# A change to a kernel

A Trainium2 kernel in raw Bass. Each change is traced through the code before it is run; then its result is given, and at the end why.

## The inputs

From the reference program:

~~~python
kernel_name = 'mk_vit_tower_postln_d1_tok_img1024_r4_bcb6dd'
~~~

The reference program's inputs, by name, type and shape:

~~~text
x: float32 [16, 3, 96, 96]
L0_tok_W: float32 [256, 768]
L0_tok_b: float32 [256]
L0_tok_cls_token: float32 [1, 1, 256]
L0_tok_pos_embedding: float32 [1, 37, 256]
L0_attn_ln1_g: float32 [256]
L0_attn_ln1_b: float32 [256]
L0_attn_ln2_g: float32 [256]
L0_attn_ln2_b: float32 [256]
L0_attn_q_U: float32 [256, 16, 48]
L0_attn_q_V: float32 [16, 48, 16]
L0_attn_q_b: float32 [16, 16]
L0_attn_k_U: float32 [256, 16, 48]
L0_attn_k_V: float32 [16, 48, 16]
L0_attn_k_b: float32 [16, 16]
L0_attn_v_U: float32 [256, 16, 48]
L0_attn_v_V: float32 [16, 48, 16]
L0_attn_v_b: float32 [16, 16]
L0_attn_out_U: float32 [256, 192]
L0_attn_out_V: float32 [192, 256]
L0_attn_out_b: float32 [256]
L0_attn_fc1_U: float32 [256, 128]
L0_attn_fc1_V: float32 [128, 1024]
L0_attn_fc1_b: float32 [1024]
L0_attn_fc2_U: float32 [1024, 128]
L0_attn_fc2_V: float32 [128, 256]
L0_attn_fc2_b: float32 [256]
L0_ffn_gate_w: float32 [15, 256]
L0_ffn_fc1_w: float32 [15, 512, 256]
L0_ffn_fc1_b: float32 [15, 512]
L0_ffn_geglu_mult: float32 [15, 256]
L0_ffn_fc2_w: float32 [15, 256, 256]
L0_ffn_fc2_b: float32 [15, 256]
L0_ffn_s_fc1_w: float32 [1024, 256]
L0_ffn_s_fc1_b: float32 [1024]
L0_ffn_s_geglu_mult: float32 [512]
L0_ffn_s_fc2_w: float32 [256, 512]
L0_ffn_s_fc2_b: float32 [256]
~~~

## The kernel

This version passes the check below. Parts that the changes do not touch are left out, as marked.

~~~python
from contextlib import ExitStack
import numpy as np
import concourse.bass as bass
from concourse import mybir
F32 = mybir.dt.float32
BF16 = mybir.dt.bfloat16
I32 = mybir.dt.int32
U32 = mybir.dt.uint32
ACT = mybir.ActivationFunctionType
ALU = mybir.AluOpType
AX = mybir.AxisListType
P = 128
B, CH, IMG, PATCH = 16, 3, 96, 16
NPATCH = (IMG // PATCH) ** 2
S = NPATCH + 1
T = B * S
# ... lines 17 to 20 left out
D = 256
DC = D // P
KP = CH * PATCH * PATCH // P
EC = 256 + B * NPATCH
# ... lines 25 to 34 left out
E, TOPK, F, FS = 15, 3, 256, 512
NS = FS // F
NE = NS + E
FC = F // P
W1C, W2C = DC * 2 * F, FC * D
WC = W1C + W2C
# ... lines 41 to 48 left out
TT = 5
# ... lines 50 to 57 left out
SUM_BANK = (6, 7, 5, 4, 3)
WARMS = 9
# ... lines 60 to 69 stand in the diff
NSUM = (T + SUMS - 1) // SUMS
SUM_LAST = T - (NSUM - 1) * SUMS
YC = PC * (TT - 1)
# ... lines 73 to 81 stand in the diff
ROWS_AHEAD = 4
LESS_TO = (3, 6, 9, E)
# ... lines 84 to 86 left out
def _col(n):
    global _v
    _v += n
    return _v - n
C_TOKB, C_POS, C_CLS = _col(DC), _col(DC * S), _col(DC)
C_LN1G, C_LN1B, C_LN2G, C_LN2B = _col(DC), _col(DC), _col(DC), _col(DC)
C_QB, C_KB, C_VB = _col(DC), _col(DC), _col(DC)
C_FC1B, C_RES = _col(FIC), _col(2 * DC)
NVEC = _v
_v = 0
# ... lines 97 to 103 stand in the diff
C_TILE_TM = _col(NT)
C_COL = _col(TOPK * TT)
NRTE = _v
def vit_tower_kernel(nc, embed, vecs, csts, vrows, ut, out_u, out_v, fc1_u, fc1_v, fc2_u, fc2_v,
                     gate, shared, experts, mults, bias1, rtes, b2, out, comb_dram, x_dram, y_dram):
    ctx = ExitStack()
    with ctx:
        def sb(name, shape, dt=F32):
            return ctx.enter_context(nc.sbuf_tensor(name, shape, dt))
        def sem(name):
            return ctx.enter_context(nc.semaphore(name))
# ... lines 115 to 117 left out
        pt_mem, tw_mem = emb_mem[:, 0:KP * B * NPATCH], emb_mem[:, KP * B * NPATCH:KP * EC]
# ... lines 119 to 137 left out
        wres = sb("wres", [P, E * WC])
# ... lines 139 to 153 left out
        fac_mem = sb("fac_mem", [P, ROWS_AHEAD * 2 * F])
# ... lines 155 to 200 left out
        mult = sb("mult", [P, E * FC])
        rte = sb("rte", [P, NRTE])
        tri_bf = sb("tri_bf", [P, P], BF16)
        ones_bf = sb("ones_bf", [P, P], BF16)
# ... lines 205 to 212 stand in the diff
        picked = sb("picked", [P, 2, TOPK * TT])
        pick_i = sb("pick_i", [P, TOPK * TT], I32)
        within_i = sb("within_i", [P, TOPK * TT], I32)
        low_bits = sb("low_bits", [P, TOPK * TT], I32)
        tm_t = sb("tm_t", [P, TOPK * TT])
# ... lines 218 to 225 stand in the diff
        stats = sb("stats", [P, TT, 6])
        moments = sb("moments", [P, TT, 2])
        dev = sb("dev", [P, 3, TT])
        hm = pt_mem[:, 0:FIC * HT].rearrange("p (f t) -> p f t", f=FIC)
# ... lines 230 to 235 left out
        hot_tile = hot_mem[:, TOPK * TT * 4 * NT:TOPK * TT * 5 * NT].rearrange("p (q i) -> p q i", q=TOPK * TT)
        mix_at = NXG * D + WC
        mix_end = mix_at + PC * (TT - 1) * SUMS
        mix = emb_mem[0:KS, mix_at:mix_end].rearrange("p (j t s) -> p j t s", j=PC, t=TT - 1)
# ... lines 240 to 246 stand in the diff
        xT = cT_mem[:, 0:2 * D].rearrange("p (a c s) -> p a c s", a=2, c=DC)
        aT = cT_mem[:, 2 * D:4 * D].rearrange("p (a f s) -> p a f s", a=2, f=FC)
        gel_r = h1_mem[:, 0:2 * F].rearrange("p (a f) -> p a f", a=2)
        a_r = fac_mem[:, 0:NAR * F].rearrange("p (a f) -> p a f", a=NAR)
        rows_st = ln_mem[:, 0:TT * D].rearrange("p (t d) -> p t d", t=TT)
        ys = ln_mem[:, TT * D:(TT + NYS) * D].rearrange("p (i d) -> p i d", i=NYS)
        f2u_mem = f2u[:, :, :].rearrange("p f r -> p (f r)")
        h3_mem = h3[:, :, :].rearrange("p c t -> p (c t)")
# ... lines 255 to 271 stand in the diff
        ld_mlp = sem("ld_mlp")
        ld_sh = [sem(f"ld_sh{e}") for e in range(NS)]
        ld_w = [sem(f"ld_w{j}") for j in range(EARLY // 2)]
# ... lines 275 to 281 stand in the diff
        emb_mm, emb_done = sem("emb_mm"), sem("emb_done")
# ... lines 283 to 299 left out
        xr_mm, xr_out = sem("xr_mm"), sem("xr_out")
# ... lines 301 to 307 stand in the diff
        fin_mm, fin_st, fin, fin_sd, fin_rs, fin_out = (
# ... lines 309 to 347 left out
        def less_first(pool, e):
# ... lines 349 to 351 left out
            for c in range(DC):
                nc.gpsimd.tensor_tensor(w1(e, c), w1(e, c), row, ALU.subtract).then_inc(less_done, 1)
        def all_scaled(eng):
            eng.wait_ge(scaled, FC * (NS + MULT_POOL))
            eng.wait_ge(scaled_a, FC * (E - MULT_POOL))
        def rows_written(eng):
            for j in range(NYS):
                eng.wait_ge(st_y[j], 16 * ((NT - 1 - j) // NYS + 1))
            eng.wait_ge(y2_mm, NT)
# ... lines 361 to 371 left out
        def _(sp):
            sp.dma_start(tw_sb[:, 0], embed[:, 0, 0:D]).then_inc(ld_emb[0], 16)
            sp.dma_start(pt_sb[:, 0], embed[:, 0, D:EC]).then_inc(ld_pt, 16)
            for k in range(1, KP):
                sp.dma_start(emb[:, k], embed[:, k]).then_inc(ld_emb[k], 16)
            sp.dma_start(vec[:, :], vecs).then_inc(ld_vec, 16)
            sp.dma_start(cst[:, :], csts).then_inc(ld_cst, 16)
            sp.dma_start(fac_mem[:, 0:3 * DC * RB * DH], vrows).then_inc(ld_vr, 16)
# ... lines 380 to 406 left out
            sp.dma_start(rte[:, :], rtes).then_inc(ld_rte, 16)
# ... lines 408 to 428 left out
            sp.dma_start(x_dram[(TT - 1) * P:T, :], rows_st[0:LAST, TT - 1]).then_inc(st_x, 16)
            sp.wait_ge(init_done, 7)
# ... lines 431 to 437 left out
            for q in range(4):
                rows = comb_dram.rearrange("e (t q c) -> e t q c", q=4, c=32)[:, :, q, :]
# ... lines 440 to 452 stand in the diff
                read_rows(nc.sync, t)
# ... lines 454 to 462 left out
        def _(pool):
# ... lines 464 to 495 left out
            def turn(p, par, ahead):
# ... lines 497 to 514 left out
            def sums(n):
                pool.wait_ge(op_done, DC * (n + 1))
                pool.tensor_tensor(half(hs, n), xc[:, n], half(h1, n), ALU.add).then_inc(sum_done, 1)
# ... lines 518 to 528 left out
            pool.tensor_copy(tri_bf[:, :], rte[:, C_TRI:C_TRI + P]).then_inc(tri_done, 1)
# ... lines 530 to 569 left out
        def _(act):
# ... lines 571 to 641 left out
            def turn(p, par, ahead):
# ... lines 643 to 697 left out
            def unit(k, u, e, n):
# ... lines 699 to 702 left out
                nc.scalar.activation(gel[:, j], ps[:, 4 + 2 * j, 0:HT], ACT.Gelu,
                                     bias=stage[:, e, WC + j:WC + j + 1]).then_inc(gel_done, 1)
# ... lines 705 to 713 left out
            def tile_in(i):
                act.wait_ge(xt_mm, i + 1)
                if i >= 2:
                    act.wait_ge(f1_mm, i - 1)
                nc.scalar.activation(xT[:, i % 2].rearrange("p c s -> p (c s)"),
                                     ps[:, 6 + i % 2, 0:D], ACT.Copy).then_inc(xt_done, 1)
            def gate(i):
                act.wait_ge(f1_mm, i + 1)
                if i >= 2:
                    act.wait_ge(a_done, i - 1)
                nc.scalar.activation(gel_r[:, i % 2], ps[:, 4 + i % 2, F:2 * F], ACT.Gelu).then_inc(ge_done, 1)
            def tile_out(i):
                act.wait_ge(y2_mm, i + 1)
# ... lines 727 to 732 left out
            for j in range(0, NT, 2):
# ... lines 734 to 737 left out
                for i in range(j + 2, min(j + 4, NT)):
                    if j:
# ... lines 740 to 746 stand in the diff
                t = TILES_OUT[i]
# ... lines 748 to 762 left out
        def _(dve):
            nc.vector.memset(fill[:, :], 0.0).then_inc(init_done, 1)
            nc.vector.memset(eps_t[:, :], EPS).then_inc(init_done, 1)
# ... lines 766 to 770 left out
            def centre_chunk(k):
                dve.wait_ge(ld_emb[k], 16)
                nc.vector.tensor_reduce(tw_sum[:, k:k + 1], tw_sb[:, k], AX.X, ALU.add).then_inc(tw_cen, 1)
                dve.wait_ge(tw_cen, 2 * k + 1)
                nc.vector.scalar_tensor_tensor(tw_sb[:, k], tw_sum[:, k:k + 1].to_broadcast([P, D]), -1.0 / D,
                                               tw_sb[:, k], ALU.mult, ALU.add).then_inc(tw_cen, 1)
            centre_chunk(0)
            nc.vector.memset(comb[:, :, :], 1.0).then_inc(init_done, 1)
            nc.vector.memset(lg[:, :, :], -BIG).then_inc(init_done, 1)
# ... lines 780 to 787 stand in the diff
                dve.wait_ge(ld_vec, 16)
                pos = vec[:, C_POS:C_POS + DC * S].rearrange("p (c s) -> p c s", c=DC)
                nc.vector.tensor_tensor(place_b[:, :, 1:S], pos[:, :, 1:S],
                                        vec[:, C_TOKB:C_TOKB + DC].unsqueeze(2).to_broadcast([P, DC, NPATCH]),
                                        ALU.add).then_inc(place_done, 1)
                nc.vector.tensor_tensor(place_b[:, :, 0], pos[:, :, 0], vec[:, C_CLS:C_CLS + DC],
                                        ALU.add).then_inc(place_done, 1)
                nc.vector.tensor_copy(place_b[:, :, S:S + 2], vec[:, C_RES:C_RES + 2 * DC].rearrange("p (c v) -> p c v", c=DC)) \
                    .then_inc(place_done, 1)
            def centre_biases():
                dve.wait_ge(mean_mm, 1)
                nc.vector.tensor_tensor(place_b[:, :, :], place_b[:, :, :],
                                        ps[:, 6, 0:S + 2].unsqueeze(1).to_broadcast([P, DC, S + 2]),
                                        ALU.subtract).then_inc(place_done, 1)
# ... lines 802 to 805 left out
            for at in (0, QB):
                nc.vector.tensor_copy(ident_bf[at:at + QB, :], cst[at:at + QB, C_ID + at:C_ID + at + S]).then_inc(init_done, 1)
            nc.vector.tensor_copy(caus_bf[:, :].rearrange("p (h s) -> p h s", h=HC),
                                  cst[:, C_CAUS:C_CAUS + S].unsqueeze(1).to_broadcast([P, HC, S])).then_inc(init_done, 1)
            for u in range(2):
                nc.vector.tensor_copy(v3[:, u, :, DH], cst[0:G3 * S, C_HEAD:C_HEAD + H]).then_inc(init_done, 1)
            centre_biases()
            dve.wait_ge(place_done, 4)
            for n in range(NH):
                nc.vector.tensor_copy(xc[:, n].rearrange("p c (b s) -> p c b s", b=HB)[:, :, :, 0],
                                      place_b[:, :, 0:1].to_broadcast([P, DC, HB])).then_inc(emb_done, 1)
            for n in range(NH):
                for c in range(DC):
                    dve.wait_ge(emb_mm, 2 * n + c + 1)
                    nc.vector.tensor_tensor(
# ... lines 821 to 823 left out
                        ALU.add).then_inc(emb_done, 1)
            def centre_weights():
                dve.wait_ge(ld_out, 32)
                nc.vector.tensor_reduce(w_sum[0:RO, 0:2], ov_sb[:, :, :], AX.X, ALU.add).then_inc(w_cen, 1)
                dve.wait_ge(ld_mlp, 96)
                nc.vector.tensor_reduce(w_sum[:, 2:3], f2v[:, :], AX.X, ALU.add).then_inc(w_cen, 1)
                dve.wait_ge(w_cen, 1)
                nc.vector.scalar_tensor_tensor(
                    ov_sb[:, :, :], w_sum[0:RO, 0:2].unsqueeze(2).to_broadcast([RO, 2, D]), -1.0 / D, ov_sb[:, :, :],
                    ALU.mult, ALU.add).then_inc(w_cen, 1)
                dve.wait_ge(w_cen, 2)
                nc.vector.scalar_tensor_tensor(
                    f2v[:, :], w_sum[:, 2:3].to_broadcast([P, D]), -1.0 / D, f2v[:, :],
                    ALU.mult, ALU.add).then_inc(w_cen, 1)
# ... lines 838 to 881 left out
            def keys_out(n):
                for c in range(DC):
                    g = 6 * n + 2 + c
                    dve.wait_ge(pr_mm, g + 1)
                    nc.vector.tensor_scalar(kT[:, c, n * HT:(n + 1) * HT], ps[:, PROJ_BANK[g], 0:HT],
                                            vec[:, C_KB + c:C_KB + c + 1], None, ALU.add).then_inc(k_done, 1)
            def by_head(par):
                return ps[0:QROWS, 2 * par:2 * par + 2, 0:HC * S].rearrange("p c (h s) -> p c h s", h=HC)
            def maxima(p, par):
                dve.wait_ge(s_mm, p + 1)
                nc.vector.tensor_reduce(mx[0:QROWS, par].rearrange("p (c h) -> p c h", c=DC), by_head(par),
                                        AX.X, ALU.max).then_inc(s_max, 1)
            def centred(p, par):
# ... lines 895 to 897 left out
                nc.vector.tensor_tensor(
                    dsc[0:QROWS, par].rearrange("p (c h) s -> p c h s", c=DC), by_head(par),
                    mx[0:QROWS, par].rearrange("p (c h) -> p c h", c=DC).unsqueeze(3)
                    .to_broadcast([QROWS, DC, HC, S]), ALU.subtract).then_inc(s_cen, 1)
# ... lines 902 to 916 left out
            def attention_out(n, chunks=(0, 1)):
                for c in chunks:
                    dve.wait_ge(op_mm, 2 * n + c + 1)
                    nc.vector.scalar_tensor_tensor(
                        h1[:, c, n * HT:(n + 1) * HT], ps[:, OP_BANK[n] + c, 0:HT],
                        res_b[:, c, 0:1],
                        xc[:, n, c], ALU.add, ALU.add).then_inc(op_done, 1)
            def context(p):
# ... lines 925 to 930 left out
                nc.vector.tensor_tensor(
                    cx[0:QROWS], sums[:, :, 0:DH],
                    rsm[0:QROWS, par].unsqueeze(2).to_broadcast([QROWS, H, DH]), ALU.mult).then_inc(cx_done, 1)
            def turn(p, par, ahead):
# ... lines 935 to 949 left out
            def mlp_out(n):
                for c in range(DC):
                    dve.wait_ge(mo_mm, 2 * n + c + 1)
                    nc.vector.scalar_tensor_tensor(
                        hs[:, c, n * HT:(n + 1) * HT], ps[:, MO_BANK + c, 0:HT], res_b[:, c, 1:2],
                        hs[:, c, n * HT:(n + 1) * HT], ALU.add, ALU.add).then_inc(mo_done, 1)
            def z1_out(n):
                dve.wait_ge(z1_mm, n + 1)
                nc.vector.tensor_scalar(z1[:, n], ps[:, n, 0:HT], z_b[:, 0:1], None, ALU.add).then_inc(z1_done, 1)
# ... lines 959 to 983 left out
            flat = mask[:, 0:TT].rearrange("p t e -> p (t e)")
            def select():
# ... lines 986 to 991 left out
                nc.vector.memset(top[:, :, TOPK:8], BIG).then_inc(top_done, 1)
# ... lines 993 to 997 left out
                nc.vector.scalar_tensor_tensor(
                    mask[:, 0:TT], rep[:, :, 0:E], -BIG / 2,
                    rte[:, C_VALID:C_VALID + TT * E].rearrange("p (t e) -> p t e", t=TT),
                    ALU.is_lt, ALU.mult).then_inc(mask_done, 1)
            def order():
# ... lines 1003 to 1008 stand in the diff
            def softmax_end():
                dve.wait_ge(gt_exp, 1)
                link(nc.vector.tensor_reduce(g1[:, :], lg[:, :, 0:E], AX.X, ALU.add))
# ... lines 1012 to 1018 left out
            def weigh():
# ... lines 1020 to 1026 left out
                nc.vector.tensor_tensor(comb[:, :, NS:NE], rep[:, :, 0:E],
                                        g1[:, :].unsqueeze(2).to_broadcast([P, TT, E]), ALU.mult).then_inc(comb_done, 1)
# ... lines 1029 to 1031 left out
            def choose_weights():
                pick_of(1, comb[:, :, NS:NE])
                dve.wait_ge(rt, RT_END + TOPK)
                reduce_pick(1, pick_done)
            def pick_of(v, of):
                for q in range(TOPK):
                    nc.vector.scalar_tensor_tensor(
                        pick[:, v, q].rearrange("p (t e) -> p t e", t=TT),
                        rank[:, :].rearrange("p (t e) -> p t e", t=TT), q + 1.0, of,
                        ALU.is_equal, ALU.mult).then_inc(rt, 1)
            def reduce_pick(v, done):
# ... lines 1043 to 1106 stand in the diff
                    nc.vector.tensor_tensor(hot_val[:, :, v], hot_tile[:, :, :],
                                            rte[:, of:of + nq].unsqueeze(2).to_broadcast([P, nq, NT]),
                                            ALU.mult).then_inc(rt, 1)
            def places_hot(k):
                nc.vector.tensor_tensor(hot[:, k * TT:(k + 1) * TT],
                                        place[:, 1, k * TT:(k + 1) * TT].unsqueeze(2).to_broadcast([P, TT, P]),
# ... lines 1113 to 1127 stand in the diff
                nc.vector.tensor_copy(tab[:, :, :].rearrange("p v i -> p (v i)"), tabs[:, NT:4 * NT]).then_inc(tab_out, 1)
                dve.wait_ge(tab_out, 1)
                nc.vector.tensor_tensor(gather_i[:, :], tabs[:, 0:NT], tab[:, 0], ALU.add).then_inc(idx_done, 1)
                nc.vector.scalar_tensor_tensor(tab[:, 1], tabs[:, 0:NT], float(YC), tab[:, 1],
                                               ALU.mult, ALU.add).then_inc(tab_out, 1)
                dve.wait_ge(tab_out, 2)
                nc.vector.tensor_tensor(tab[:, 1], tab[:, 1], tab[:, 2], ALU.add).then_inc(tab_out, 1)
# ... lines 1135 to 1137 left out
            def routing(k):
# ... lines 1139 to 1146 left out
                if k == 4:
                    for q in range(TOPK):
                        places_hot(q)
                if k == 5:
                    tables()
# ... lines 1152 to 1157 stand in the diff
                dve.wait_ge(gel_done, k + 1)
                if n == 1 and u < 3:
                    dve.wait_ge(y_mm, u + 1)
                nc.vector.scalar_tensor_tensor(
                    a_sh[:, u] if u < 3 else a_late[:, n * HT:(n + 1) * HT], ps[:, 5 + 2 * j, 0:HT], stage[:, e, WC + FC + j:WC + FC + j + 1], gel[:, j],
                    ALU.add, ALU.mult).then_inc(t1_done, 1)
                routing(k)
            shared_units(unit)
            def add_input(n):
                for c in range(DC):
                    dve.wait_ge(y_mm, 3 * (n + 1))
                    nc.vector.tensor_tensor(hs[:, c, n * HT:(n + 1) * HT], ps[:, 2 * n + c, 0:HT],
                                            h3[:, c, n * HT:(n + 1) * HT], ALU.add).then_inc(y_done, 1)
            add_input(0)
            add_input(1)
            def gated(i):
# ... lines 1174 to 1176 left out
                if i >= NAR:
                    dve.wait_ge(at_mm, i - NAR + 1)
                nc.vector.tensor_tensor(a_r[:, i % NAR], ps[:, 4 + i % 2, 0:F], gel_r[:, i % 2],
                                        ALU.mult).then_inc(a_done, 1)
            def gated_in(i):
                dve.wait_ge(at_mm, i + 1)
                if i >= 2:
                    dve.wait_ge(y2_mm, i - 1)
                nc.vector.tensor_copy(aT[:, i % 2].rearrange("p f s -> p (f s)"),
                                      ps[:, 2 + i % 2, 0:F]).then_inc(at_done, 1)
# ... lines 1187 to 1193 left out
            def mixing_last(j):
                rows = slice(SUMS * j, SUMS * (j + 1))
                nc.vector.tensor_tensor(
                    mix_last[:, j],
# ... lines 1198 to 1208 stand in the diff
                if j == 2:
# ... lines 1210 to 1212 left out
                if 4 <= j < 4 + 2 * PC:
                    for k in range(TOPK):
                        mixing((j - 4) // 2, k)
# ... lines 1216 to 1221 stand in the diff
                rows = P if t < TT - 1 else LAST
# ... lines 1223 to 1226 left out
            def last_scale(i):
# ... lines 1228 to 1235 left out
                else:
                    nc.vector.tensor_scalar(rows_st[0:rows, t], ps[0:rows, SUM_BANK[t], 0:D], moments[0:rows, t, 0:1],
                                            dev[0:rows, 1, t:t + 1], ALU.subtract, ALU.mult).then_inc(last_done, 1)
# ... lines 1239 to 1244 left out
        def _(pe):
# ... lines 1246 to 1284 left out
            pe.wait_ge(init_done, 1)
            keep_clock(7, 12)
            for k in range(KP):
                if k == 0:
                    pe.wait_ge(ld_pt, 16)
# ... lines 1290 to 1364 left out
            projection(6)
# ... lines 1366 to 1372 stand in the diff
            pe.wait_ge(cmp_done, 4)
# ... lines 1374 to 1400 left out
            def turn(p, par, ahead):
# ... lines 1402 to 1524 left out
            def slot_table():
                for q in range(TOPK * TT):
# ... lines 1527 to 1533 stand in the diff
            def down(n, u):
# ... lines 1535 to 1593 left out
            def lower_expert(i):
                at = column(i)
# ... lines 1596 to 1605 stand in the diff
                    pe.wait_ge(a_done, i - 1)
# ... lines 1607 to 1614 stand in the diff
                    for rows, weights in weights_1(i, c):
                        last = mm(ps[rows, 4 + i % 2, :], xT[:, i % 2, c, rows], weights, c == 0, c == DC - 1)
                last.then_inc(f1_mm, 1)
            def gated_transposed(i):
                pe.wait_ge(a_done, i + 1)
                if i == 0:
                    pe.wait_ge(y_done, NH * DC)
                if i >= 2:
                    pe.wait_ge(at_done, i - 1)
                for f in range(FC):
                    last = nc.tensor.transpose(ps[:, 2 + i % 2, f * P:(f + 1) * P], a_r[:, i % NAR, f * P:(f + 1) * P], ident)
# ... lines 1626 to 1631 stand in the diff
                    for rows, weights in weights_2(i, f):
                        last = mm(ps[rows, i % 2, 0:D], aT[:, i % 2, f, rows], weights, f == 0, f == FC - 1)
                last.then_inc(y2_mm, 1)
                del lower[i]
            pe.wait_ge(own_done, 1)
# ... lines 1637 to 1640 left out
            for j in range(0, NT, 2):
# ... lines 1642 to 1650 left out
                for i in range(max(j - 2, 0), j):
# ... lines 1652 to 1659 stand in the diff
            for t in range(TT):
# ... lines 1661 to 1679 left out
            pe.wait_ge(mix_done, TOPK * PC + NSUM - YC)
# ... lines 1681 to 1692 left out
def kernel(**inputs):
# ... lines 1694 to 1734 left out
    w1 = np.concatenate([sw1, a["ffn_fc1_w"]])
    w2 = np.concatenate([sw2, a["ffn_fc2_w"]])
    b1 = np.concatenate([sb1, a["ffn_fc1_b"]])
    mult = np.concatenate([a["ffn_s_geglu_mult"].reshape(NS, F), a["ffn_geglu_mult"]])
# ... lines 1739 to 1745 left out
    arrays["experts"] = np.concatenate([np.concatenate(weights(e), axis=1) for e in range(NS, NE)])
    arrays["mults"] = np.concatenate([columns(mult[e]) for e in range(NS, NE)], axis=1)
    arrays["bias1"] = b1[NS:]
    e_, q_ = np.arange(E), np.arange(TOPK * TT)
# ... lines 1750 to 1757 stand in the diff
        np.where(c_ < YC, c_, TOPK * (c_ - YC) + q_ // TT)], axis=1).astype(f32)
    arrays["b2"] = np.concatenate([a["ffn_s_fc2_b"][None], np.zeros((NS - 1, D), f32), a["ffn_fc2_b"]])
    arrays = {k: np.ascontiguousarray(v) for k, v in arrays.items()}
# ... lines 1761 to 1769 left out
~~~

## The check

Each version is built for the chip and then run in the instruction-level simulator with its race detector on. The run must end, and the outputs must be finite and agree with the reference within bounds. A version can fail by a data race, a semaphore race, a deadlock, NaN or inf, wrong values, a read of memory that it has not written, or a refusal by the build. The simulator fills memory that was never written with NaN and refuses most reads of bytes that still belong to an earlier tile. The race detector takes semaphore waits and drains, with what follows from them, as order. Queue order serves between TensorE's matmuls and transposes, except in the row-tile case below; on another engine it does not order a compute instruction's write after an earlier compute instruction's read, whatever the distance. It also counts as data races, when nothing orders them, two engines on one PSUM bank and 32-partition quadrant, reads included; two matmuls from different row tiles of one tiling mode into one bank and quadrant; and two Pool instructions in which different Q7 cores both read or both write the same 16 partitions, the cores being counted from each operand's start partition. A wait on an engine's compute instruction covers its earlier compute instructions. Most reads of SBUF or PSUM bytes last written under another tensor's name are refused, padding included.

## Change 1, to the kernel above

~~~diff
--- before.py
+++ after.py
@@ -60,10 +60,14 @@
 LOG_COLS = 32
 NEWTON = 3
 BIG = 3e38
-TM = 64
-PT = P // TM
-NT = ((T * TOPK - E) // TM + E + PT - 1) // PT
+TM, TQ = 64, 32
+PT, PQ = P // TM, P // TQ
+QUARTERS = (T * TOPK - E) // TQ + E
+NT = (QUARTERS + PQ - 1) // PQ
 NTT = NT * PT
+NB = max(QUARTERS - E - PT * NT, E)
+NPAIR = (NB + 1) // 2
+assert NB + E <= PT * NT
 SUMS = 32
 PC = P // SUMS
 KS = TOPK * SUMS
@@ -73,9 +77,11 @@
 YROWS = NT * P + P * YC
 TILES_OUT = (0, 1, 4, 2, 3)
 HELD = TOPK * (NSUM - YC)
-NCOPY = NT - E
-NOVER = NTT - E
-RT_END = 28
+COLUMNS = (10, 11, 12, 13, 0, 14, 1, 15, 2, 16, 3, 17, 4, 5, 6, 7, 8, 9)
+assert sorted(COLUMNS) == list(range(NT))
+AT = [COLUMNS.index(n) for n in range(NPAIR)]
+W1_PAIRS, W2_PAIRS = 3, 4
+RT_END = 42
 NXG = 6
 NYS = 4
 NAR = 4
@@ -97,7 +103,7 @@
 C_ID, C_BLK, C_GRP, C_CAUS, C_ROWS, C_HEAD = _col(P), _col(HR), _col(DC * G3), _col(S), _col(RB * 4), _col(H)
 NCST = _v
 _v = 0
-C_TRI, C_IOTA, C_TILE, C_128E, C_CA = _col(P), _col(P), _col(NTT), _col(E), _col(E)
+C_TRI, C_IOTA, C_TILE, C_128E, C_CA = _col(P), _col(P), _col(NT + NB), _col(E), _col(E)
 C_VALID, C_RESET, C_INV = _col(TT * E), _col(TT * E), _col(TOPK * TT)
 C_PLACE, C_FIRST = _col(1), _col(TOPK * TT)
 C_DST, C_DUMP = _col(TOPK * TT), _col(NT)
@@ -205,8 +211,10 @@
         zrow = sb("zrow", [P, D])
         mask = sb("mask", [P, TT + 1, E], BF16)
         rank = sb("rank", [P, TT * E])
-        over = sb("over", [P, 5, E])
-        over_i = sb("over_i", [P, E], I32)
+        over = sb("over", [P, 11, E])
+        over_i = sb("over_i", [P, 3, E], I32)
+        pairs2 = sb("pairs2", [P, 1])
+        odd_t = sb("odd_t", [P, TT * E])
         slot = sb("slot", [P, TT * E])
         jump = sb("jump", [P, TT * E])
         pick = pair_mem[:, 0:2 * TOPK * TT * E].rearrange("p (v q n) -> p v q n", v=2, q=TOPK)
@@ -218,8 +226,9 @@
         start_t = sb("start_t", [P, TOPK * TT])
         place = sb("place", [P, 2, TOPK * TT])
         upper = sb("upper", [P, TOPK * TT])
-        owner_f = sb("owner_f", [P, NOVER])
-        owner_i = sb("owner_i", [P, NOVER], I32)
+        owner_f = sb("owner_f", [P, NT + NB])
+        owner_i = sb("owner_i", [P, NT + NB], I32)
+        wrap = sb("wrap", [P, NB])
         tab = sb("tab", [P, 3, NT])
         gather_i = sb("gather_i", [P, NT], U32)
         dest_i = sb("dest_i", [P, NT], U32)
@@ -240,7 +249,8 @@
         mix_last = emb_mem[KS:P, mix_end:mix_end + PC * TOPK * SUMS].rearrange("p (j k s) -> p j k s", j=PC, k=TOPK)
         y_sums = y_dram[NT * P:YROWS, :].rearrange("(p c) d -> p c d", p=P)
         owner_at = NXG * D + TOPK * TT * P // 2
-        owner = pt_mem[:, owner_at:owner_at + NOVER * E].rearrange("p (i e) -> p i e", e=E)
+        owner = pt_mem[:, owner_at:owner_at + NT * E].rearrange("p (i e) -> p i e", e=E)
+        owner_b = pt_mem[:, owner_at + NT * E:owner_at + (NT + 2 * NB) * E].rearrange("p (i e) -> p i e", e=2 * E)
         a_sh = xn_mem[:, 0:3 * HT].rearrange("p (u t) -> p u t", u=3)
         a_late = h1_mem[:, 2 * F:2 * F + T]
         gel = h0_mem[:, 0:2 * HT].rearrange("p (j t) -> p j t", j=2)
@@ -255,17 +265,18 @@
         copy_w1 = [stage_mem[:, 0:W1C], stage_mem[:, WC:WC + W1C], pt_mem[:, NXG * D:NXG * D + W1C],
                    f1v[:, 0:W1C], xn_mem[:, 0:W1C], h0_mem[:, 0:W1C]]
         copy_w2 = [stage_mem[:, W1C:WC], h3_mem[:, W2C:2 * W2C], pt_mem[:, NXG * D + W1C:NXG * D + WC],
-                   f2u_mem[:, 0:W2C], f2u_mem[:, W2C:2 * W2C], h3_mem[:, 0:W2C]]
+                   f2u_mem[:, 0:W2C], f2u_mem[:, W2C:2 * W2C], h3_mem[:, 0:W2C],
+                   fac_mem[:, NAR * F:NAR * F + W2C], fac_mem[:, NAR * F + W2C:NAR * F + 2 * W2C]]
         yr = wres[:, 0:YC * D].rearrange("p (c d) -> p c d", c=YC)
         def w1(e, c):
             return wres[:, bass.ds(e * WC + c * 2 * F, 2 * F)]
         def w2(e, f):
             return wres[:, bass.ds(e * WC + W1C + f * D, D)]
         def column(i):
-            return (i + NCOPY) % NT
+            return COLUMNS[i]
         ps = ctx.enter_context(nc.psum_tensor("ps", [P, 8, 512], F32))
-        ld_emb = [sem(f"ld_emb{k}") for k in range(KP)]
-        ld_pt = sem("ld_pt")
+        ld_chunk = [sem(f"ld_chunk_then_copy{k}") for k in range(KP + 1)]
+        ld_emb, ld_pt = ld_chunk[0:KP], ld_chunk[KP]
         ld_cst, ld_vec, ld_out = sem("ld_cst"), sem("ld_vec"), sem("ld_out_w")
         ld_qkv = [sem(f"ld_qkv{i}") for i in range(3)]
         ld_vr, vx_done, spread_done = sem("ld_vr"), sem("vx_done"), sem("spread_done")
@@ -275,7 +286,9 @@
         ld_rte = sem("ld_rte")
         ld_xg = [sem(f"ld_xg{j}") for j in range(NXG)]
         ld_y = [sem(f"ld_y{t}") for t in range(TT - 1)]
-        ld_c17, ld_copy = sem("ld_c17"), sem("ld_copy")
+        ld_c17 = sem("ld_c17")
+        ld_cw1, ld_cw2 = ld_chunk[0:W1_PAIRS], ld_chunk[W1_PAIRS:W1_PAIRS + W2_PAIRS]
+        cw1_done, cw2_done = sem("cw1_done"), sem("cw2_done")
         st_comb, st_out, st_x = sem("st_comb"), sem("st_out"), sem("st_x")
         st_y = [sem(f"st_y{j}") for j in range(NYS)]
         init_done, tri_done = sem("init_done"), sem("tri_done")
@@ -301,7 +314,6 @@
         mix_done, last_done, st_zero = sem("mix_done"), sem("last_done"), sem("st_zero")
         mask_done, pos_mm, comb_done, rt, hot_done, pick_done = (
             sem(n) for n in ("mask_done", "pos_mm", "comb_done", "route", "hot_done", "pick_done"))
-        rt_init = sem("route_init")
         own_done, tab_mm, tab_out, idx_done = sem("own_done"), sem("tab_mm"), sem("tab_out"), sem("idx_done")
         xt_mm, xt_done, f1_mm, ge_done, a_done = (sem(n) for n in ("xt_mm", "xt_done", "f1_mm", "ge_done", "a_done"))
         at_mm, at_done, y2_mm, ys_done = sem("at_mm"), sem("at_done"), sem("y2_mm"), sem("ys_done")
@@ -440,13 +452,29 @@
                 sp.dma_start(rows, combT[32 * q:32 * q + NE, :, :]).then_inc(st_comb, 16)
             sp.wait_ge(st_comb, 64)
             sp.dma_start(comb17[:, :], comb_dram[:, 0:T]).then_inc(ld_c17, 16)
-            sp.wait_ge(own_done, 1)
+            sp.wait_ge(own_done, 2)
             all_scaled(sp)
-            for k in range(NCOPY):
-                e = sp.value_load(owner_i[0:1, NT + k:NT + k + 1], min_val=0, max_val=E - 1)
-                sp.wait_ge(f1_mm, 2 * k + 1)
-                sp.dma_start(copy_w1[k], wres[:, bass.ds(e * WC, W1C)]).then_inc(ld_copy, 16)
-                sp.dma_start(copy_w2[k], wres[:, bass.ds(e * WC + W1C, W2C)]).then_inc(ld_copy, 16)
+            sp.wait_ge(f1_mm, 1)
+            copied = {}
+            def copy_first(n):
+                e = sp.value_load(owner_i[0:1, NT + 2 * n:NT + 2 * n + 1], min_val=0, max_val=E - 1)
+                if n >= W1_PAIRS:
+                    sp.wait_ge(f1_mm, AT[n - W1_PAIRS] + 1)
+                sp.dma_start(copy_w1[2 * (n % W1_PAIRS)], wres[:, bass.ds(e * WC, W1C)]).then_inc(ld_cw1[n % W1_PAIRS], 16)
+                copied[n] = e
+            def copy_second(n):
+                if n >= W2_PAIRS:
+                    sp.wait_ge(y2_mm, AT[n - W2_PAIRS] + 1)
+                sp.dma_start(copy_w2[2 * (n % W2_PAIRS)], wres[:, bass.ds(copied[n] * WC + W1C, W2C)]) \
+                    .then_inc(ld_cw2[n % W2_PAIRS], 16)
+                del copied[n]
+            for n in range(NPAIR):
+                copy_first(n)
+                if 0 < n < NPAIR - 2:
+                    copy_second(n - 1)
+            copy_second(NPAIR - 3)
+            copy_second(NPAIR - 2)
+            copy_second(NPAIR - 1)
             sp.wait_ge(st_zero, 16)
             rows_written(sp)
             for t in range(TT - 1):
@@ -740,7 +768,7 @@
                         tile_in(i)
                 for i in range(max(j - 4, 0), max(j - 2, 0)):
                     tile_out(i)
-            for i in range(NT - 3, NT):
+            for i in range(NT - 4, NT):
                 tile_out(i)
             warm(ACT.Sqrt)
             def last_sd(i):
@@ -780,8 +808,8 @@
             nc.vector.memset(mask[:, :, :], 0.0).then_inc(init_done, 1)
             nc.vector.memset(ones_bf[:, :], 1.0).then_inc(init_done, 1)
             nc.vector.memset(zrow[:, :], 0.0).then_inc(init_done, 1)
-            nc.vector.memset(low_bits[:, :], TM - 1).then_inc(rt_init, 1)
-            nc.vector.memset(tm_t[:, :], float(TM)).then_inc(rt_init, 1)
+            nc.vector.memset(low_bits[:, :], TM - 1).then_inc(init_done, 1)
+            nc.vector.memset(tm_t[:, :], float(TM)).then_inc(init_done, 1)
             for k in range(1, KP):
                 centre_chunk(k)
             def place_biases():
@@ -1003,6 +1031,8 @@
                 dve.wait_ge(mask_done, 1)
                 nc.vector.tensor_tensor_scan(rank[:, :], rte[:, C_RESET:C_RESET + TT * E], flat, 0.0,
                                              ALU.mult, ALU.add).then_inc(rt, 1)
+                dve.wait_ge(rt, 1)
+                nc.vector.tensor_tensor(rank[:, :], rank[:, :], flat, ALU.mult).then_inc(rt, 1)
             def softmax_start():
                 link(nc.vector.tensor_tensor(lg[:, :, 0:E], lg[:, :, 0:E], top[:, :, 0:1].to_broadcast([P, TT, E]),
                                              ALU.subtract))
@@ -1043,64 +1073,78 @@
                 nc.vector.tensor_reduce(picked[:, v, :],
                                         pick[:, v, :, :].rearrange("p q (t e) -> p (q t) e", t=TT),
                                         AX.X, ALU.add).then_inc(done, 1)
+            counts, upto, before, ends = (over[:, i:i + 2] for i in (0, 2, 4, 6))
+            far, odd_far, least = (over[:, i] for i in (8, 9, 10))
             def slots():
-                held, extra, upto, before, far = (over[:, i] for i in range(5))
                 posn = ps[:, 3, 0:(TT + 1) * E]
+                places = posn[:, 0:TT * E].rearrange("p (t e) -> p t e", t=TT)
                 dve.wait_ge(pos_mm, 1)
-                nc.vector.tensor_scalar(over_i[:, :], posn[:, TT * E:], float(TM - 1), None, ALU.add).then_inc(rt, 1)
-                nc.vector.tensor_tensor(slot[:, :].rearrange("p (t e) -> p t e", t=TT),
-                                        posn[:, 0:TT * E].rearrange("p (t e) -> p t e", t=TT),
+                nc.vector.tensor_scalar(over_i[:, 0], posn[:, TT * E:], 1.0, -1.0, ALU.max, ALU.add).then_inc(rt, 1)
+                nc.vector.tensor_tensor(slot[:, :].rearrange("p (t e) -> p t e", t=TT), places,
                                         rte[:, C_128E:C_128E + E].unsqueeze(1).to_broadcast([P, TT, E]),
                                         ALU.add).then_inc(rt, 1)
                 dve.wait_ge(rt, 3)
-                nc.vector.tensor_scalar(over_i[:, :], over_i[:, :], TM.bit_length() - 1, None,
+                nc.vector.tensor_scalar(over_i[:, 1], over_i[:, 0], TM.bit_length() - 1, None,
                                         ALU.arith_shift_right).then_inc(rt, 1)
-                dve.wait_ge(rt, 4)
-                nc.vector.scalar_tensor_tensor(extra, over_i[:, :], 1.0, rte[:, C_VALID:C_VALID + E],
-                                               ALU.max, ALU.subtract).then_inc(rt, 1)
-                dve.wait_ge(rt, 5)
-                nc.vector.tensor_tensor_scan(upto, extra, zrow[:, 0:E], 0.0, ALU.add, ALU.add).then_inc(rt, 1)
+                nc.vector.tensor_scalar(over_i[:, 2], over_i[:, 0], TQ.bit_length() - 1, 1,
+                                        ALU.arith_shift_right, ALU.bitwise_and).then_inc(rt, 1)
                 dve.wait_ge(rt, 6)
-                nc.vector.tensor_tensor(before, upto, extra, ALU.subtract).then_inc(rt, 1)
+                nc.vector.tensor_copy(counts, over_i[:, 1:3]).then_inc(rt, 1)
                 dve.wait_ge(rt, 7)
-                nc.vector.scalar_tensor_tensor(far, before, float(TM), rte[:, C_CA:C_CA + E],
+                nc.vector.tensor_tensor_scan(upto.rearrange("p v e -> p (v e)"), rte[:, C_RESET:C_RESET + 2 * E],
+                                             counts.rearrange("p v e -> p (v e)"), 0.0, ALU.mult, ALU.add).then_inc(rt, 1)
+                nc.vector.tensor_scalar(least, counts[:, 0], float(TM), TQ - 0.5, ALU.mult, ALU.add).then_inc(rt, 1)
+                dve.wait_ge(rt, 8)
+                nc.vector.tensor_tensor(before, upto, counts, ALU.subtract).then_inc(rt, 1)
+                nc.vector.tensor_scalar(pairs2[:, :], upto[:, 0, E - 1:E], float(NT), 2.0, ALU.max, ALU.mult).then_inc(rt, 1)
+                dve.wait_ge(rt, 9)
+                nc.vector.tensor_tensor(odd_t[:, :].rearrange("p (t e) -> p t e", t=TT), places,
+                                        least.unsqueeze(1).to_broadcast([P, TT, E]), ALU.is_gt).then_inc(rt, 1)
+                dve.wait_ge(rt, 10)
+                nc.vector.scalar_tensor_tensor(far, before[:, 0], float(TM), rte[:, C_CA:C_CA + E],
                                                ALU.mult, ALU.add).then_inc(rt, 1)
-                dve.wait_ge(rt, 8)
+                nc.vector.scalar_tensor_tensor(odd_far, upto[:, 0], -2.0, before[:, 1], ALU.mult, ALU.add).then_inc(rt, 1)
+                dve.wait_ge(rt, 13)
                 nc.vector.scalar_tensor_tensor(
-                    jump[:, :].rearrange("p (t e) -> p t e", t=TT),
-                    posn[:, 0:TT * E].rearrange("p (t e) -> p t e", t=TT), TM - 0.5,
+                    jump[:, :].rearrange("p (t e) -> p t e", t=TT), places, TQ - 0.5,
                     far.unsqueeze(1).to_broadcast([P, TT, E]), ALU.is_gt, ALU.mult).then_inc(rt, 1)
-                dve.wait_ge(rt, 9)
+                dve.wait_ge(rt, 14)
+                nc.vector.tensor_scalar(odd_far, odd_far, pairs2[:, 0:1], float(TQ), ALU.add, ALU.mult).then_inc(rt, 1)
+                dve.wait_ge(rt, 15)
                 nc.vector.tensor_tensor(slot[:, :], slot[:, :], jump[:, :], ALU.add).then_inc(rt, 1)
-                dve.wait_ge(rt, 10)
-                nc.vector.tensor_tensor(jump[:, :], slot[:, :], flat, ALU.mult).then_inc(rt, 1)
+                dve.wait_ge(rt, 16)
+                nc.vector.tensor_tensor(odd_t[:, :].rearrange("p (t e) -> p t e", t=TT),
+                                        odd_t[:, :].rearrange("p (t e) -> p t e", t=TT),
+                                        odd_far.unsqueeze(1).to_broadcast([P, TT, E]), ALU.mult).then_inc(rt, 1)
+                dve.wait_ge(rt, 18)
+                nc.vector.tensor_tensor(slot[:, :], slot[:, :], odd_t[:, :], ALU.add).then_inc(rt, 1)
             def choose():
-                dve.wait_ge(rt, 11)
-                pick_of(0, jump[:, :].rearrange("p (t e) -> p t e", t=TT))
-                dve.wait_ge(rt, 14)
+                dve.wait_ge(rt, 19)
+                pick_of(0, slot[:, :].rearrange("p (t e) -> p t e", t=TT))
+                dve.wait_ge(rt, 22)
                 reduce_pick(0, rt)
-                dve.wait_ge(rt, 15)
+                dve.wait_ge(rt, 23)
                 nc.vector.tensor_tensor(pick_i[:, :], picked[:, 0], rte[:, C_INV:C_INV + TOPK * TT],
                                         ALU.add).then_inc(rt, 1)
-                dve.wait_ge(rt_init, 2)
-                dve.wait_ge(rt, 16)
+                dve.wait_ge(init_done, 9)
+                dve.wait_ge(rt, 24)
                 nc.vector.tensor_tensor(within_i[:, :], pick_i[:, :], low_bits[:, :], ALU.bitwise_and).then_inc(rt, 1)
                 nc.vector.scalar_tensor_tensor(upper[:, :], pick_i[:, :], NT * TM - 0.5, tm_t[:, :],
                                                ALU.is_ge, ALU.mult).then_inc(rt, 1)
-                dve.wait_ge(rt, 17)
+                dve.wait_ge(rt, 25)
                 nc.vector.tensor_tensor(start_t[:, :], pick_i[:, :], within_i[:, :], ALU.subtract).then_inc(rt, 1)
-                dve.wait_ge(rt, 18)
+                dve.wait_ge(rt, 26)
                 nc.vector.tensor_tensor(place[:, 1], within_i[:, :], upper[:, :], ALU.add).then_inc(rt, 1)
-                dve.wait_ge(rt, 19)
+                dve.wait_ge(rt, 27)
                 nc.vector.scalar_tensor_tensor(place[:, 0], upper[:, :], -float(NT), start_t[:, :],
                                                ALU.mult, ALU.add).then_inc(rt, 1)
             nq = TOPK * TT
             def groups_hot():
-                dve.wait_ge(rt, 21)
+                dve.wait_ge(rt, 29)
                 nc.vector.tensor_tensor(hot_tile[:, :, :], place[:, 0].unsqueeze(2).to_broadcast([P, nq, NT]),
                                         rte[:, C_TILE_TM:C_TILE_TM + NT].unsqueeze(1).to_broadcast([P, nq, NT]),
                                         ALU.is_equal).then_inc(rt, 1)
-                dve.wait_ge(rt, 22)
+                dve.wait_ge(rt, 30)
                 nc.vector.tensor_scalar(hot_val[:, :, 0], hot_tile[:, :, :], rte[:, C_PLACE:C_PLACE + 1], None,
                                         ALU.mult).then_inc(rt, 1)
                 for v, of in ((1, C_FIRST), (2, C_DST), (3, C_COL)):
@@ -1113,15 +1157,30 @@
                                         rte[:, C_IOTA:C_IOTA + P].unsqueeze(1).to_broadcast([P, TT, P]),
                                         ALU.is_equal).then_inc(hot_done, 1)
             def owners():
-                upto = over[:, 2]
-                nc.vector.tensor_tensor(owner[:, :, :], upto.unsqueeze(1).to_broadcast([P, NOVER, E]),
-                                        rte[:, C_TILE:C_TILE + NOVER].unsqueeze(2).to_broadcast([P, NOVER, E]),
+                nc.vector.tensor_tensor(owner[:, :, :], upto[:, 0].unsqueeze(1).to_broadcast([P, NT, E]),
+                                        rte[:, C_TILE:C_TILE + NT].unsqueeze(2).to_broadcast([P, NT, E]),
                                         ALU.is_le).then_inc(rt, 1)
-                dve.wait_ge(rt, 27)
-                nc.vector.tensor_reduce(owner_f[:, :], owner[:, :, :], AX.X, ALU.add).then_inc(rt, 1)
+                dve.wait_ge(rt, 35)
+                nc.vector.tensor_reduce(owner_f[:, 0:NT], owner[:, :, :], AX.X, ALU.add).then_inc(rt, 1)
+                dve.wait_ge(rt, 36)
+                nc.vector.tensor_scalar(owner_i[:, 0:NT], owner_f[:, 0:NT], E - 1.0, None,
+                                        ALU.min).then_inc(own_done, 1)
+            def owners_copied():
+                nc.vector.tensor_scalar(ends[:, 0], upto[:, 0], 2.0, None, ALU.mult).then_inc(rt, 1)
+                nc.vector.tensor_scalar(ends[:, 1], upto[:, 1], pairs2[:, 0:1], None, ALU.add).then_inc(rt, 1)
+                dve.wait_ge(rt, 38)
+                nc.vector.tensor_tensor(owner_b[:, :, :],
+                                        ends.rearrange("p v e -> p (v e)").unsqueeze(1).to_broadcast([P, NB, 2 * E]),
+                                        rte[:, C_TILE + NT:C_TILE + NT + NB].unsqueeze(2).to_broadcast([P, NB, 2 * E]),
+                                        ALU.is_le).then_inc(rt, 1)
+                dve.wait_ge(rt, 39)
+                nc.vector.tensor_reduce(owner_f[:, NT:], owner_b[:, :, :], AX.X, ALU.add).then_inc(rt, 1)
+                dve.wait_ge(rt, 40)
+                nc.vector.tensor_scalar(wrap[:, :], owner_f[:, NT:], E - 0.5, -float(E), ALU.is_ge, ALU.mult).then_inc(rt, 1)
+                dve.wait_ge(rt, 41)
+                nc.vector.tensor_tensor(wrap[:, :], wrap[:, :], owner_f[:, NT:], ALU.add).then_inc(rt, 1)
                 dve.wait_ge(rt, RT_END)
-                nc.vector.tensor_scalar(owner_i[:, :], owner_f[:, :], E - 1.0, None,
-                                        ALU.min).then_inc(own_done, 1)
+                nc.vector.tensor_scalar(owner_i[:, NT:], wrap[:, :], E - 1.0, None, ALU.min).then_inc(own_done, 1)
             def tables():
                 dve.wait_ge(tab_mm, 1)
                 tabs = ps[:, 3, 0:4 * NT]
@@ -1152,6 +1211,8 @@
                 if k == 6:
                     owners()
                     softmax_start()
+                if k == 7:
+                    owners_copied()
             def unit(k, u, e, n):
                 j = u % 2
                 dve.wait_ge(x_mm, k + 1)
@@ -1198,11 +1259,49 @@
                     cst[rows, C_ID + SUMS * j:C_ID + SUMS * (j + 1)].unsqueeze(1).to_broadcast([SUMS, TOPK, SUMS]),
                     picked[rows, 1].rearrange("p (k t) -> p k t", t=TT)[:, :, TT - 1:TT].to_broadcast([SUMS, TOPK, SUMS]),
                     ALU.mult).then_inc(mix_done, 1)
+            def first_copied(n):
+                if n == 0:
+                    dve.wait_ge(own_done, 2)
+                    all_scaled(dve)
+                e = dve.value_load(owner_i[0:1, NT + 2 * n + 1:NT + 2 * n + 2], min_val=0, max_val=E - 1)
+                dve.wait_ge(f1_mm, AT[n - W1_PAIRS] + 1 if n >= W1_PAIRS else 1)
+                for c in range(DC):
+                    nc.vector.tensor_copy(copy_w1[2 * (n % W1_PAIRS) + 1][:, c * 2 * F:(c + 1) * 2 * F],
+                                          w1(e, c)).then_inc(cw1_done, 1)
+                odd[n] = e
+            def second_copied(n):
+                if n >= W2_PAIRS:
+                    dve.wait_ge(y2_mm, AT[n - W2_PAIRS] + 1)
+                nc.vector.tensor_copy(copy_w2[2 * (n % W2_PAIRS) + 1],
+                                      wres[:, bass.ds(odd[n] * WC + W1C, W2C)]).then_inc(cw2_done, 1)
+                del odd[n]
+            odd = {}
+            def copies(turn):
+                if turn < 4:
+                    first_copied(turn)
+                if 1 <= turn <= 4:
+                    second_copied(turn - 1)
+                if turn == 4:
+                    first_copied(4)
+                    first_copied(5)
+                if turn == 5:
+                    second_copied(4)
+                    first_copied(6)
+                    second_copied(5)
+                if turn == 6:
+                    first_copied(7)
+                    second_copied(6)
+                    first_copied(8)
+                if turn == 7:
+                    second_copied(7)
+                if turn == 8:
+                    second_copied(8)
             for j in range(0, NT, 2):
                 for i in range(j, min(j + 2, NT)):
                     gated(i)
                 for i in range(max(j - 2, 0), j):
                     gated_in(i)
+                copies(j // 2)
                 if j == 0:
                     softmax_end()
                     weigh()
@@ -1216,6 +1315,7 @@
                 if j == 4 + 2 * PC:
                     for k in range(NSUM - YC):
                         mixing_last(k)
+            gated_in(NT - 2)
             gated_in(NT - 1)
             def last_norm(i):
                 t = TILES_OUT[i]
@@ -1366,7 +1466,7 @@
             projection(7)
             pe.wait_ge(vt_done, 2)
             staged_for_scores(0)
-            pe.wait_ge(init_done, 12)
+            pe.wait_ge(init_done, 14)
             scores(0, 0)
             projection(8)
             projection(9)
@@ -1527,7 +1627,7 @@
                     if q % TT == 0:
                         pe.wait_ge(hot_done, q // TT + 1)
                     if q == 0:
-                        pe.wait_ge(rt, 26)
+                        pe.wait_ge(rt, 34)
                     last = mm(ps[:, 3, 0:4 * NT], hot[:, q],
                               hot_val[:, q].rearrange("p v i -> p (v i)"), q == 0, q == TOPK * TT - 1)
                 last.then_inc(tab_mm, 1)
@@ -1596,10 +1696,18 @@
                 lower[i] = pe.value_load(owner_i[0:1, at:at + 1], min_val=0, max_val=E - 1)
             def weights_1(i, c):
                 yield slice(0, TM), w1(lower[i], c)
-                yield slice(TM, P), w1(i, c) if i < E else copy_w1[i - E][:, c * 2 * F:(c + 1) * 2 * F]
+                n = column(i)
+                for h in range(PT):
+                    v = PT * n + h
+                    yield slice(TM + TQ * h, TM + TQ * (h + 1)), \
+                        copy_w1[2 * (n % W1_PAIRS) + h][:, c * 2 * F:(c + 1) * 2 * F] if v < NB else w1(min(v - NB, E - 1), c)
             def weights_2(i, f):
                 yield slice(0, TM), w2(lower[i], f)
-                yield slice(TM, P), w2(i, f) if i < E else copy_w2[i - E][:, f * D:(f + 1) * D]
+                n = column(i)
+                for h in range(PT):
+                    v = PT * n + h
+                    yield slice(TM + TQ * h, TM + TQ * (h + 1)), \
+                        copy_w2[2 * (n % W2_PAIRS) + h][:, f * D:(f + 1) * D] if v < NB else w2(min(v - NB, E - 1), f)
             def first(i):
                 pe.wait_ge(xt_done, i + 1)
                 if i >= 2:
@@ -1607,8 +1715,11 @@
                 if i == 0:
                     pe.wait_ge(ld_rte, 48)
                     all_scaled(pe)
-                if i == E:
-                    pe.wait_ge(ld_copy, 32 * NCOPY)
+                n = column(i)
+                if n < NPAIR:
+                    pe.wait_ge(ld_cw1[n % W1_PAIRS], 16 * (n // W1_PAIRS + 2))
+                    if PT * n + 1 < NB:
+                        pe.wait_ge(cw1_done, DC * (n + 1))
                 if i == 0:
                     pe.wait_ge(idx_done, 1)
                 for c in range(DC):
@@ -1626,6 +1737,11 @@
                 last.then_inc(at_mm, 1)
             def second(i):
                 pe.wait_ge(at_done, i + 1)
+                n = column(i)
+                if n < NPAIR:
+                    pe.wait_ge(ld_cw2[n % W2_PAIRS], 16 * (n // W2_PAIRS + 2))
+                    if PT * n + 1 < NB:
+                        pe.wait_ge(cw2_done, n + 1)
                 if i >= 2:
                     pe.wait_ge(ys_done, i - 1)
                 for f in range(FC):
@@ -1652,8 +1768,10 @@
                     gated_transposed(i)
                 for i in range(max(j - 4, 0), max(j - 2, 0)):
                     second(i)
+            second(NT - 4)
+            gated_transposed(NT - 2)
+            second(NT - 3)
             gated_transposed(NT - 1)
-            second(NT - 3)
             second(NT - 2)
             second(NT - 1)
             pe.wait_ge(ld_c17, 16)
@@ -1750,8 +1868,9 @@
     token = (q_ % TT)[None, :] * P + p
     c_ = token // SUMS
     arrays["rtes"] = np.concatenate([
-        p < np.arange(P)[None, :], np.tile(np.arange(P), (P, 1)), np.tile(np.arange(NTT), (P, 1)),
-        np.tile(TM * (NOVER + e_), (P, 1)), np.tile(-TM * (NOVER + 1 + e_), (P, 1)),
+        p < np.arange(P)[None, :], np.tile(np.arange(P), (P, 1)),
+        np.tile(np.concatenate([np.arange(NT), PT * NT + np.arange(NB)]), (P, 1)),
+        np.tile(TQ * (PT * NT + NB + e_), (P, 1)), np.tile(-TQ * (PT * NT + NB + 1 + e_), (P, 1)),
         np.repeat(np.arange(TT)[None, :] * P + p < T, E, axis=1), np.tile(np.tile(e_ > 0, TT), (P, 1)),
         np.where(token < T, 0, 2 * NTT * TM), p % SUMS, P * (q_ % TT)[None, :] + p // SUMS * SUMS,
         np.where(c_ < YC, NT * P + SUMS * YC * (q_ // TT)[None, :], NT * P + KS * YC), P * np.arange(NT)[None, :] + p, np.tile(TM * np.arange(NT), (P, 1)),
~~~

### Trace

1. Hunks in order.
- Constants: TQ=32, PQ=4, QUARTERS, NT, NB, NPAIR; then COLUMNS, AT, W1_PAIRS=3, W2_PAIRS=4, RT_END=42.
- `rtes`: C_TILE becomes NT+NB wide.
- SBUF: over, over_i, pairs2, odd_t, owner_f, owner_i, wrap; owner_b is a view in pt_mem.
- copy_w2 gains two fac_mem buffers; the load semaphores are reused for copies; cw1_done and cw2_done are new; rt_init goes.
- SP copies even members of each pair, DVE the odd ones.
- ACT, DVE and PE tails are altered for an even NT.
- Memset counts move from rt_init to init_done (12 becomes 14).
- Routing arithmetic has new rt numbers.
- PE upper weights are two 32-row quarters, with new waits.
- Host tables C_TILE, C_128E and C_CA change.

2. Constants. T=592, so QUARTERS=1761//32+15=70 and NT=73//4=18. NTT=36, NB=max(70-15-36,15)=19, NPAIR=10, and 34<=36 holds. COLUMNS is a permutation of 0..17. AT = 4,6,8,10,12,13,14,15,16,17.

3. Does the slot arithmetic place each token once? An expert with count n has c0=(n-1)>>6 halves and c1=((n-1)>>5)&1. Its own quarter takes places 0..31. Beyond 31.5, `far` gives slot = place-32+64*before0. Beyond `least`=64*c0+31.5, the added value is 32*(pairs2+before1-2*upto0), so the slot becomes 32*(pairs2+before1)+(place-32-64*c0). That is the intended odd quarter. Total extra quarters are at most 55=36+19. If the halves number 18 or fewer, the odd quarters number at most 15, below 19. Own quarters end at 32*70=2240. The scan over 2E resets at e=0 through C_RESET, which is `e_ > 0` tiled.

4. Slot to column. Slots from 1152 up get upper=64 and start-1152. 1152 is a multiple of 64, so column is v//2 and half v%2, matching `v = PT * n + h`. Own quarters are v=19+e, matching `w1(min(v - NB, E - 1), c)`; v=34,35 hold no token. Invalid tokens start at 4608 and land at 3456, above 17*64.

5. Owners. The lower owner counts upto0<=i. A copied quarter at 36+v counts both end lists. While 36+v is inside a pair, the second count is zero because ends1>=pairs2. Otherwise the first count is 15 and `wrap` subtracts 15. Padding is capped at 14.

6. rt numbering. Scan 1, mask product 2, over_i0 3, slot 4, shifts 5 and 6, copy 7, scan 8, least 9, before 10, pairs2 11, odd_t 12, far 13, odd_far 14, jump 15, odd_far 16, slot 17, odd_t 18, slot 19. Each reader's wait covers its producers: far waits 10, jump 13, the odd_far update 14, the odd_t product 16, the last sum 18. Picks are 20..22, reduce 23, pick_i 24, within 25, upper 26, start 27, place 28 and 29, hot_tile 30, hot_val 31..34. PE waits 34. Owners are 35 and 36; copied owners 37..42. `wait_ge(rt, RT_END + TOPK)` is 45, right after three more picks. Masking rank leaves selected ranks 1..3, so dropping the product with flat on slots is sound.

7. Are the operands legal? Shift and AND pair two raw-bit operations on int32. `tensor_copy(counts, ...)` converts to fp32. pairs2 is a [P,1] fp32 scalar. Only one input of each instruction lies in PSUM.

8. Quarter matmuls. Outputs are ps partitions 0:64, 64:96, 96:128 with K=128. The Trainium skill's TensorE page puts the column tile at an output start of 0/32/64/96. All use the same rows, so no row-tile clash exists. The PSUM page clears has_written per bank and quadrant, so three groups opened at c==0 in distinct quadrants do not erase one another.

9. Scratch extents. owner starts at 1536+960=2496 and ends at 2766; owner_b ends at 3336, below 3456. mix begins at 3072 and overlaps owner_b. Can mix overwrite before the reduce has read? DVE waits rt 40 after that reduce, so the write follows. fac_mem holds 2048 words; new buffers are 1024:1536 and 1536:2048, beyond a_r.

10. Semaphore counts. Each ld_chunk gets 16 from its first load. Copy n=0 makes 32=16*(0//3+2); n=3 makes 48. Copy n+3 is issued after f1_mm passes AT[n]+1, and first(AT[n]) waited for copy n, so two copies never share one semaphore in flight. The w2 side does the same with y2_mm. Early waits on 16 in PE and DVE precede f1_mm and own_done, which SP waits.

11. SP order: F0 F1 S0 F2 S1 F3(f1>=5) S2 F4(7) S3 F5(9) S4(y2>=5) F6(f1>=11) S5(y2>=7) F7(13) S6(y2>=9) F8(14) F9(15) S7(y2>=11) S8(13) S9(14). first(15) needs F7; by then second(9) is issued, y2 reaches 10. first(16) needs F8, behind y2>=9. second(17) needs S9 after second(13), which is issued earlier. No cycle.

12. DVE order. Turn 4 (j=8): second 3, first 4 and 5; f1 is 10 after gated(9). PE first(12),(13) need cw1_done 10 and 12, present. Turn 5: second_copied(5) needs y2>=7, second(6) in PE trip j=10, whose weights n=1 and at_done 7 exist. Turn 6: first 7 (f1>=13), second 6 (y2>=9), first 8 (f1>=14), all met at PE j=12. Turn 7 needs y2>=11 from PE j=14; turn 8 needs y2>=13 from second(12), whose cw2_done>=5 came at turn 5. All close.

13. Tails. After the loop PE runs second 14, transpose 16, second 15, transpose 17, second 16, second 17. gated_in(16) needs y2>=15 and gated_in(17) 16, both issued before they are needed. transpose(17) needs at_done>=16, done in DVE trip j=16. ACT tile_out covers 14..17.

14. Same-engine overwrites on DVE. copy_w2[1] lies on h3_mem, read by add_input. PE waits y_done before transpose 0, and gated_in(0) waits at_mm before turn 1, so order follows. stage_mem[WC:] at turn 0: DVE read its scalars in the units, and add_input waited y_mm>=6, behind the downs that waited on them.

15. SP now writes xn_mem (copy_w1[4]) after f1_mm>=1 instead of 9. a_sh is read by the shared downs. Do those precede first(0)? The calls of down stand in left-out lines; the printed placement, with the expert loop after them, suggests so. The later load into yr follows y2_mm>=18, and PE waited every copy before that.

16. init_done: seven memsets, low_bits 8, tm_t 9, then five more make 14. The waits of 9 and 14 fit; sp's 7 still ends at zrow. Waits in left-out lines cannot be tested. SBUF growth is under 1 KiB and the total cannot be formed.

17. Weighing. No fault was met. The riskiest access is the early SP copy into xn_mem and stage_mem, closed as far as printed by `sp.wait_ge(f1_mm, 1)` with PE's order; the reused pairs close through AT. The forecast is a pass, with residual doubt over unseen lines and space.

Verdict before the run: it passes the check (chance of passing: 79 in 100).

### Result

The version passed the check. It also gave the right result on a Trainium2 chip.

## Why change 1 passed

A near version deadlocked:

~~~text
DeadlockException: Deadlock detected!
simulate(): machine quiescent with 5 timeline(s) still parked — deadlock:
  Core 0: PE waits for SP, SP waits for PE.
  Core 0: PE is stuck at I-4236 (FusedRegOps, just before kernel.py:338): ld_chunk_then_copy0 (Sem100) is 64 and must be >= 80. SP I-379 (DMACopy, kernel.py:462) would add 16, but comes 6 instructions after I-4120, where SP is stuck.
  Core 0: SP is stuck at I-4120 (FusedRegOps, just before kernel.py:465): y2_mm (Sem223) is 12 and must be >= 13. PE I-3907 (Matmult, kernel.py:338) would add 1, but comes 23 instructions after I-4236, where PE is stuck; 5 more instructions would add to it.
[cut]
~~~

From that version to this one:

~~~diff
--- before.py
+++ after.py
@@ -456,13 +456,24 @@
             all_scaled(sp)
             sp.wait_ge(f1_mm, 1)
-            for n in range(NPAIR):
+            copied = {}
+            def copy_first(n):
                 e = sp.value_load(owner_i[0:1, NT + 2 * n:NT + 2 * n + 1], min_val=0, max_val=E - 1)
                 if n >= W1_PAIRS:
                     sp.wait_ge(f1_mm, AT[n - W1_PAIRS] + 1)
                 sp.dma_start(copy_w1[2 * (n % W1_PAIRS)], wres[:, bass.ds(e * WC, W1C)]).then_inc(ld_cw1[n % W1_PAIRS], 16)
+                copied[n] = e
+            def copy_second(n):
                 if n >= W2_PAIRS:
                     sp.wait_ge(y2_mm, AT[n - W2_PAIRS] + 1)
-                sp.dma_start(copy_w2[2 * (n % W2_PAIRS)], wres[:, bass.ds(e * WC + W1C, W2C)]) \
+                sp.dma_start(copy_w2[2 * (n % W2_PAIRS)], wres[:, bass.ds(copied[n] * WC + W1C, W2C)]) \
                     .then_inc(ld_cw2[n % W2_PAIRS], 16)
+                del copied[n]
+            for n in range(NPAIR):
+                copy_first(n)
+                if 0 < n < NPAIR - 2:
+                    copy_second(n - 1)
+            copy_second(NPAIR - 3)
+            copy_second(NPAIR - 2)
+            copy_second(NPAIR - 1)
             sp.wait_ge(st_zero, 16)
             rows_written(sp)
~~~

SP issues DMAs in program order, so a first-layer copy placed behind a second-layer copy inherits its `y2_mm` wait. PE's `first(17)` has column 9, so it waits for `ld_cw1[0]` at 16*(9//3+2)=80, met only by copy 9.

In the near version each trip did both copies. Copy 8's second half waits `y2_mm` for AT[4]+1=13 and stood before copy 9's first half. PE had reached only 12, and `second(12)`, the thirteenth, comes behind `first(17)` on PE. The message shows both ends: `ld_chunk_then_copy0` is 64, needs 80, and the adding DMACopy is behind the SP wait; `y2_mm` is 12, needs 13, and the adding Matmult is behind the PE wait.

Here `if 0 < n < NPAIR - 2` skips the second copy in trips 8 and 9. Before `copy_first(9)` the highest `y2_mm` wait is 9 (`copy_second(6)`), and its own wait is `f1_mm` at AT[6]+1=15, met by `first(14)`. The waits of 11, 13 and 14 follow. The other weak point is buffer reuse: copy n+3 or n+4 waits for the matmuls that read copy n through `AT`.

The rule, from the code and message, is that a wait holds back everything behind it on its queue. The pass and the chip run agree.

The trace in hindsight. Step 11 decided it: its SP list puts "F8(14) F9(15)" before "S7(y2>=11) S8(13) S9(14)", and each value recounts from `AT`. It closed `first(15)`, `first(16)` and `second(17)` in words but never named `first(17)` needing copy 9, the very edge that broke the near version, so the closure was partly implicit. Step 17 ranked the early copy into xn_mem as riskiest instead. Step 15 rested on left-out calls of `down`, and step 16 left unseen waits and the space total open. The build and simulator pass settle the space, the waits and that order for the simulator; the correct chip result agrees.

To carry over. When one in-order queue feeds two stages of a pipelined consumer, list for each copy the highest wait ahead of it on that queue, and check that the consumer can reach that count before it needs the copy, above all for the last copies.
